# Wait values that guard the turning of the last two column sums at the start of the row sweep

A Trainium2 kernel in raw Bass, reviewed for correctness before it was run.

## The reference

~~~python
import numpy as np
import jax
import jax.numpy as jnp
def _softmax(x, axis=-1):
    return jax.nn.softmax(x, axis=axis)
def _gelu(x):
    return jax.nn.gelu(x, approximate=True)
def _silu(x):
    return jax.nn.silu(x)
def _sigmoid(x):
    return jax.nn.sigmoid(x)
def _layernorm(x, axis=-1, eps=1e-05):
    m = jnp.mean(x, axis=axis, keepdims=True)
    v = jnp.var(x, axis=axis, keepdims=True)
    return (x - m) / jnp.sqrt(v + eps)
def _scatter_add(tgt, idx, src, axis=0):
    return tgt.at[idx].add(src)
def _segment_sum(src, seg, n):
    return jax.ops.segment_sum(src, seg, n)
kernel_name = 'mk_adj_resnorm_d2_adj_r2_2e3fe5'
def setup_inputs(seed: int=0):
    np.random.seed(seed)
    _w = jnp.asarray
    def _rec_inputs():
        import jax
        import jax.numpy as jnp
        _gk = jax.random.key(seed)
        x = 0.0001732 + 1 * jax.random.normal(jax.random.fold_in(_gk, 1), (5120, 64), jnp.float32)
        _w = (1.0 + jnp.arange(5120, dtype=jnp.float32)) ** (-0.5)
        _w = _w / _w.mean()
        _pij = jnp.clip(0.003125 * _w[:, None] * _w[None, :], 0.0, 1.0)
        _a = jax.random.uniform(jax.random.fold_in(_gk, 2), (5120, 5120)) < _pij
        _af = _a.astype(jnp.float32)
        _af = _af * jax.random.uniform(jax.random.fold_in(_gk, 3), (5120, 5120), jnp.float32, 0.05, 0.02)
        adj = _af
        return (x, adj)
    x, adj = _rec_inputs()
    def _L0_gnn_setup():
        import jax, jax.numpy as jnp
        import numpy as np
        N_USERS = 2048
        N_ITEMS = 3072
        EMB = 64
        LN_EPS = 1e-05
        key = jax.random.key(seed)
        ks = jax.random.split(key, 10)
        N = N_USERS + N_ITEMS
        ego = jax.random.normal(ks[0], (N, EMB), jnp.float32)
        adj = (jax.random.uniform(ks[1], (N, N), jnp.float32) < 0.01).astype(jnp.float32) * 0.02
        xav = float(np.sqrt(6.0 / (EMB + EMB)))
        W_u = jax.random.uniform(ks[2], (EMB, EMB), jnp.float32, -xav, xav)
        W_i = jax.random.uniform(ks[3], (EMB, EMB), jnp.float32, -xav, xav)
        diag_u = jax.random.uniform(ks[4], (N_USERS,), jnp.float32, 0.99, 1.01)
        diag_i = jax.random.uniform(ks[5], (N_ITEMS,), jnp.float32, 0.99, 1.01)
        par_u = jax.random.uniform(ks[6], (2,), jnp.float32, 0.0, 0.99)
        par_i = jax.random.uniform(ks[7], (2,), jnp.float32, 0.0, 0.99)
        ln_gamma = jnp.ones((EMB,), jnp.float32)
        ln_beta = jnp.zeros((EMB,), jnp.float32)
        return {'ego_embeddings': ego, 'adj': adj, 'W_u': W_u, 'diag_u': diag_u, 'par_u': par_u, 'W_i': W_i, 'diag_i': diag_i, 'par_i': par_i, 'ln_gamma': ln_gamma, 'ln_beta': ln_beta}
    _L0_gnn_all = _L0_gnn_setup()
    _L0_gnn_in = {k: v for k, v in _L0_gnn_all.items() if k in ('W_u', 'diag_u', 'par_u', 'W_i', 'diag_i', 'par_i', 'ln_gamma', 'ln_beta')}
    del _L0_gnn_all
    def _L1_gnn_setup():
        import jax, jax.numpy as jnp
        import numpy as np
        N, F_IN, F_OUT, K = (8192, 64, 64, 3)
        key = jax.random.key(seed)
        k1, k2, k3, k4 = jax.random.split(key, 4)
        x = jax.random.normal(k1, (N, F_IN), dtype=jnp.float32)
        L_tilde = jax.random.normal(k2, (N, N), dtype=jnp.float32) / np.float32(np.sqrt(N))
        stdv = 1.0 / np.sqrt(F_OUT)
        weights = jax.random.uniform(k3, (K + 1, F_IN, F_OUT), dtype=jnp.float32, minval=-stdv, maxval=stdv)
        bias = jax.random.uniform(k4, (F_OUT,), dtype=jnp.float32, minval=-stdv, maxval=stdv)
        return {'x': x, 'L_tilde': L_tilde, 'weights': weights, 'bias': bias}
    _L1_gnn_all = _L1_gnn_setup()
    _L1_gnn_in = {k: v for k, v in _L1_gnn_all.items() if k in ('weights', 'bias')}
    del _L1_gnn_all
    return {'x': x, 'adj': adj, 'L0_gnn_W_u': _L0_gnn_in['W_u'], 'L0_gnn_diag_u': _L0_gnn_in['diag_u'], 'L0_gnn_par_u': _L0_gnn_in['par_u'], 'L0_gnn_W_i': _L0_gnn_in['W_i'], 'L0_gnn_diag_i': _L0_gnn_in['diag_i'], 'L0_gnn_par_i': _L0_gnn_in['par_i'], 'L0_gnn_ln_gamma': _L0_gnn_in['ln_gamma'], 'L0_gnn_ln_beta': _L0_gnn_in['ln_beta'], 'L1_gnn_weights': _L1_gnn_in['weights'], 'L1_gnn_bias': _L1_gnn_in['bias']}
def reference(x, adj, L0_gnn_W_u, L0_gnn_diag_u, L0_gnn_par_u, L0_gnn_W_i, L0_gnn_diag_i, L0_gnn_par_i, L0_gnn_ln_gamma, L0_gnn_ln_beta, L1_gnn_weights, L1_gnn_bias):
    import jax
    import jax.numpy as jnp
    def _L0_gnn_ref(ego_embeddings, adj, W_u, diag_u, par_u, W_i, diag_i, par_i, ln_gamma, ln_beta):
        import jax, jax.numpy as jnp
        import numpy as np
        N_USERS = 2048
        N_ITEMS = 3072
        EMB = 64
        LN_EPS = 1e-05
        nu = diag_u.shape[0]
        res = ego_embeddings
        ego_u = ego_embeddings[:nu]
        ego_i = ego_embeddings[nu:]
        u = par_u[0] * par_u[1] * (diag_u[:, None] * ego_u @ W_u) + ego_u
        i = par_i[0] * par_i[1] * (diag_i[:, None] * ego_i @ W_i) + ego_i
        e = jnp.concatenate([u, i], axis=0)
        h = adj @ (adj.T @ e)
        mu = jnp.mean(h, axis=-1, keepdims=True)
        var = jnp.var(h, axis=-1, keepdims=True)
        out = (h - mu) * jax.lax.rsqrt(var + LN_EPS) * ln_gamma + ln_beta + res
        return out
    def _L1_gnn_ref(x, L_tilde, weights, bias):
        import jax, jax.numpy as jnp
        import numpy as np
        N, F_IN, F_OUT, K = (8192, 64, 64, 3)
        T_prev = x
        out = T_prev @ weights[0]
        T_curr = L_tilde @ x
        out = out + T_curr @ weights[1]
        for k in range(2, K + 1):
            T_next = 2.0 * (L_tilde @ T_curr) - T_prev
            out = out + T_next @ weights[k]
            T_prev, T_curr = (T_curr, T_next)
        return out + bias
    x = _layernorm(x + _L0_gnn_ref(x, adj, L0_gnn_W_u, L0_gnn_diag_u, L0_gnn_par_u, L0_gnn_W_i, L0_gnn_diag_i, L0_gnn_par_i, L0_gnn_ln_gamma, L0_gnn_ln_beta), axis=-1)
    x = _layernorm(x + _L1_gnn_ref(x, adj, L1_gnn_weights, L1_gnn_bias), axis=-1)
    return x
_drawn_inputs = setup_inputs
def setup_inputs(seed=0):
    import zlib
    import numpy as np
    out = dict(_drawn_inputs(seed))
    spreads = {'L0_gnn_ln_gamma': (1.0, 0.2), 'L0_gnn_ln_beta': (0.0, 0.1)}
    factors = {'L0_gnn_diag_u': 8.0, 'L0_gnn_W_i': 6.07, 'L0_gnn_diag_i': 8.0}
    for name, (base, spread) in spreads.items():
        noise = np.random.default_rng([zlib.crc32(name.encode()), seed]).standard_normal(out[name].shape)
        drawn = base * np.exp(spread * noise) if base else spread * noise
        out[name] = jnp.asarray(drawn.astype(out[name].dtype))
    for name, factor in factors.items():
        out[name] = (out[name] * factor).astype(out[name].dtype)
    return out
~~~

## The kernel before

This version deadlocked:

~~~text
DeadlockException: Deadlock detected!
simulate(): machine quiescent with 8 timeline(s) still parked — deadlock:
  core 0 I-1495: parked on SemWait { wait: SyncWait { sync_type: semaphore, id: 127, ant_name: Some("col_ready"), wait_mode: sem_ge_imm, wait_value: Some(10), wait_reg: None }, receive_overhead_ns: 12 }
  core 0 I-3406: parked on SemWait { wait: SyncWait { sync_type: semaphore, id: 132, ant_name: Some("row_done"), wait_mode: sem_ge_imm, wait_value: Some(1), wait_reg: None }, receive_overhead_ns: 4 }
  core 0 I-393: parked on SemWait { wait: SyncWait { sync_type: semaphore, id: 130, ant_name: Some("blocks_used"), wait_mode: sem_ge_imm, wait_value: Some(1), wait_reg: None }, receive_overhead_ns: 0 }
  core 0 I-4063: parked on SemWait { wait: SyncWait { sync_type: semaphore, id: 126, ant_name: Some("col_turned"), wait_mode: sem_ge_imm, wait_value: Some(9), wait_reg: None }, receive_overhead_ns: 7 }
  core 0 I-4065: parked on DeviceAcquire { device: Engine { engine: DVE, component: WAIT_STAGE }, role: OTHER, parts: DeviceParts { mask: 65535, mode: 0 } }
  core 0 I-4067: parked on DeviceAcquire { device: Engine { engine: DVE, component: WAIT_STAGE }, role: OTHER, parts: DeviceParts { mask: 65535, mode: 0 } }
  core 0 I-5125: parked on SemWait { wait: SyncWait { sync_type: semaphore, id: 142, ant_name: Some("var_ready"), wait_mode: sem_ge_reg, wait_value: None, wait_reg: Some("Pool_tmp_5122") }, receive_overhead_ns: 35 }
[cut]
~~~

~~~python
import numpy as np
import concourse.bass as bass
import concourse.mybir as mybir
from concourse.alu_op_type import AluOpType as ALU
F32 = mybir.dt.float32
ACT = mybir.ActivationFunctionType
N, D = 5120, 64
USERS = 2048
P = 128
BLK = 512
SUB = BLK // P
NB = N // BLK
TILES = N // P
FUSED = 4
PLAIN = NB - FUSED
RING = NB
EPS = 1e-5
LO, HI = slice(0, D), slice(D, 2 * D)
def unit_of(s, i):
    return NB * s + (i if s % 2 == 0 else NB - 1 - i)
def row_of(u):
    return u // NB, (u % NB if (u // NB) % 2 == 0 else NB - 1 - u % NB)
UNITS = 4 * NB
def row_blocks(s, i):
    if s == 0 and i < PLAIN:
        return ([("single", j, LO, -1) for j in range(i, PLAIN)]
                + [("pair", j, None, unit_of(0, j)) for j in range(i)])
    if s == 0:
        return [("pair", j, None, unit_of(0, j)) for j in range(PLAIN)]
    if s == 1:
        return ([("single", j, HI, unit_of(0, j)) for j in range(min(PLAIN, i), i + 1)]
                + [("pair", j, None, unit_of(1, j)) for j in range(NB - 1, i, -1)])
    if s == 2:
        return ([("single", i, LO, unit_of(1, i))]
                + [("pair", j, None, unit_of(2, j)) for j in range(i)])
    js = list(range(NB - 1, i - 1, -1))
    if i == NB - 2:
        js.reverse()
    return [("single", j, HI, unit_of(2, j)) for j in js]
AHEAD = {NB: [(NB, 0), (NB, 1), (NB, 2), (NB + 1, 0), (NB + 1, 1), (NB + 1, 2)],
         2 * NB: [(2 * NB + 1, 0), (2 * NB + 2, 0)],
         3 * NB: [(3 * NB + 1, 0)]}
EARLY = [block for blocks in AHEAD.values() for block in blocks]
def sweep_order():
    for u in range(UNITS):
        row = row_blocks(*row_of(u))
        own = [m for m in range(len(row)) if (u, m) not in EARLY]
        work = [("block", *block) for block in AHEAD.get(u, [])]
        at_once = not work and row[own[0]][3] == u - 1
        work += [("block", u, m) for m in own]
        work.insert(0 if at_once else 1, ("turn", u, 0))
        yield from work
def has(kind, u):
    return any(b[0] == kind for b in row_blocks(*row_of(u)))
def stays(j):
    return j == NB - 1
def dve_sums(u):
    return row_of(u) != (3, 0)
def act_sums(u):
    s, i = row_of(u)
    return s > 0 or i >= PLAIN
def act_saves(u):
    return row_of(u)[0] < 3 and has("pair", u)
def upto(flag, u):
    return sum(flag(v) for v in range(u + 1))
def both(u):
    return has("single", u) and has("pair", u)
def projection(u):
    return u - NB
def projections_in(u):
    if u == 2 * NB:
        return [u - 2, u - 1]
    return [u - 2] if NB <= u - 2 < 2 * NB - 2 else []
LANES = 2
LEFT = (FUSED, FUSED + 1)
assert LEFT[-1] == PLAIN - 1
COLS = NB
LEFTS = NB // 2
LEFT_SPLIT = (2, 3)
LEFT_FIRST = ((0, 6, (0, 4)), (0, 7, (0, 4)), (0, 8, (0, 4)), (1, 9, (0, 2)))
LEFT_LAST = ((0, 9, (0, 4)), (1, 9, (2, 4)))
OTHERS = NB + LEFTS
SHIFT = len(LEFT_FIRST) - LEFTS
LAST_H = ((0, 1), (0, 2), (0, 3), (0, 4), (1, 1), (1, 2), (1, 3), (2, 1), (2, 2), (3, 1))
assert len(LAST_H) == NB
ALL_H = FUSED * NB
def left_of(k, q):
    n = 0 if k < LEFT_SPLIT[0] else 1
    return n, LEFT_SPLIT[n] * (q - 1) + k - n * LEFT_SPLIT[0], (0, SUB)
def h_before(i):
    return ZEROED + (FUSED - 1) * NB + i + 1
def by_pe(b):
    return b % 2 == 1
ZEROED = 2
class Steps:
    def __init__(self, eng, sem):
        self.eng, self.sem, self.base, self.n = eng, sem, 0, 0
    def link(self, ins):
        self.n += 1
        ins.then_inc(self.sem, 1)
        self.eng.wait_ge(self.sem, self.base + self.n)
def build(nc, a_nat, a_tr, x, xT, diag, rows, weights, out):
    from contextlib import ExitStack
    ctx = ExitStack()
    with ctx:
        def sb(name, shape):
            return ctx.enter_context(nc.sbuf_tensor(name, shape, F32))
        def sem(name):
            return ctx.enter_context(nc.semaphore(name))
        ring = sb("ring", [P, RING, SUB, BLK])
        kept = sb("kept", [P, NB, SUB, BLK])
        ops = sb("ops", [P, TILES, 2 * D])
        acc = sb("acc", [P, TILES, D])
        save = sb("save", [P, NB, BLK])
        sums = sb("sums", [P, 2, BLK])
        tmp = sb("tmp", [P, SUB, D])
        work = sb("work", [P, SUB, D])
        pfused = sb("pfused", [P, SUB, D])
        result = pfused
        feat = sb("feat", [P, BLK])
        ident = sb("ident", [P, P])
        w_pair = sb("w_pair", [P, 2 * D])
        w_z = sb("w_z", [P, 2 * D])
        w_w = sb("w_w", [P, 2 * D])
        rows_sb = sb("rows_sb", [P, 3 * D + 4])
        gamma_sb, beta_sb, bias_sb = (rows_sb[:, n * D:(n + 1) * D] for n in range(3))
        par_sb = rows_sb[:, 3 * D:]
        diag_sb, coef = sb("diag_sb", [P, TILES]), sb("coef", [P, 2])
        stats, mv = sb("stats", [P, SUB, 6]), sb("mv", [P, SUB, 2])
        veps, rstd, minus_half = sb("veps", [P, SUB]), sb("rstd", [P, SUB]), sb("minus_half", [P, SUB])
        xT_sb = save[:, 0:NB // 2, :].rearrange("p b c -> p (b c)")
        w_in = feat[:, 0:8 * D]
        w_ui, w_ii, w10_in, w32_in, w22_in, w33_in = (w_in[:, a * D:b * D] for a, b in (
            (0, 2), (2, 4), (4, 5), (5, 6), (6, 7), (7, 8)))
        bank = [ctx.enter_context(nc.psum_tensor(f"bank{n}", [P, BLK], F32)) for n in range(8)]
        PAIR_BANK, TURN_BANK, PROJ_BANK = 4, 6, 7
        LEFT_BANK = 2
        e_feat = feat[:, :].rearrange("p (k a f) -> p k a f", k=2, a=SUB)
        e_left = (e_feat[:, 0], e_feat[:, 1], work[:, :, :], e_feat[:, 0], e_feat[:, 1])
        def single_bank_of(u):
            return u % 4
        loaded = [sem(f"loaded{n}") for n in range(RING)]
        xT_in = [sem(f"xT_in{n}") for n in range(2)]
        x_in = [sem(f"x_in{n}") for n in range(2)]
        inputs_in = sem("inputs_in")
        weights_ready = sem("weights_ready")
        const_step = sem("const_step")
        xw_done = sem("xw_done")
        e_ready = sem("e_ready")
        others_used = sem("others_used")
        fused_done = sem("fused_done")
        slice_turned = sem("slice_turned")
        slice_kept = sem("slice_kept")
        block_kept = sem("block_kept")
        e_placed = sem("e_placed")
        col_out = sem("col_out")
        col_turned = sem("col_turned")
        col_ready = sem("col_ready")
        h_done = sem("h_done")
        h_saved = sem("h_saved")
        blocks_used = sem("blocks_used")
        singles_done = sem("singles_done")
        row_done = sem("row_done")
        sum_a, sum_d = sem("sum_a"), sem("sum_d")
        saved = sem("saved")
        row_turned = sem("row_turned")
        row_ready = sem("row_ready")
        pair_turned = sem("pair_turned")
        feat_ready = sem("feat_ready")
        proj_done = sem("proj_done")
        proj_used = sem("proj_used")
        var_ready, rstd_ready = sem("var_ready"), sem("rstd_ready")
        dve_step = sem("dve_step")
        result_ready = sem("result_ready")
        stored = sem("stored")
        block = ctx.enter_context(nc.Block())
        INPUTS = 3
        NORMS = 3 * NB
        GROUPS = TILES // SUB // 2
        def group_bank(g):
            return (4, 5, 6, 7, 3)[g]
        HALF = RING // 2
        def fused_slot(b):
            return b % HALF
        def fused_loads(q, b):
            return NB // HALF * q + b // HALF + 1
        def plain_place(b, first):
            return b + b // 2 + (0 if first else SHIFT)
        def left_place(k, first):
            return 3 * k + 2 + (0 if first else SHIFT)
        LAST_PLACES = tuple(OTHERS + SHIFT + n for n in range(len(LEFT_LAST)))
        def other_slot(g):
            return HALF + g % HALF
        def other_loads(q, g):
            return OTHERS // HALF * q + g // HALF + 1
        def others_count(q, g):
            return OTHERS * q + g + 1
        def turned_before(q, b):
            return NB // 2 * q + b // 2
        def turned_count(q, lane):
            return LANES * q + lane + 1
        G = LAST_PLACES[-1] + 1 - HALF
        FREED = (fused_slot(5), fused_slot(6), fused_slot(7), other_slot(G), other_slot(G + 1),
                 other_slot(G + 2), fused_slot(9), other_slot(G + 3), other_slot(G + 4), fused_slot(8))
        assert sorted(FREED) == list(range(RING))
        PARTS = (slice(0, 2 * SUB), slice(2 * SUB, TILES // 2))
        x_half = x.rearrange("p (h t) d -> p h t d", h=2)
        acc_half = acc[:, :, :].rearrange("p (h t) d -> p h t d", h=2)
        @block.sync
        def _(sp):
            def load(slot, src, slices=(0, SUB)):
                part = slice(*slices)
                sp.dma_start(ring[:, slot, part], src[:, part]).then_inc(loaded[slot], 16)
            def block_at(at):
                return a_nat[bass.ds(at, 1)].rearrange("o p (a c) -> p (o a) c", a=SUB)
            def wait_fused(q, b):
                if by_pe(b):
                    sp.wait_ge(slice_turned, SUB * (turned_before(q, b) + 1))
                else:
                    sp.wait_ge(block_kept, turned_before(q, b) + 1)
            def load_other(q, g, at, slices=(0, SUB)):
                if g >= HALF or not isinstance(q, int):
                    sp.wait_ge(others_used, others_count(q, g - HALF))
                load(other_slot(g), block_at(at), slices)
            def turn(q, first):
                for b in range(NB):
                    if b >= HALF:
                        wait_fused(q, b - HALF)
                    elif not first:
                        wait_fused(q - 1, b + NB - HALF)
                    load(fused_slot(b), block_at((q + PLAIN) * NB + b))
                    load_other(q, plain_place(b, first), q * NB + b)
                    k = b // 2
                    if b % 2 and not (first and k >= len(LEFT_FIRST)):
                        n, row, slices = LEFT_FIRST[k] if first else left_of(k, q)
                        load_other(q, left_place(k, first), LEFT[n] * NB + row, slices)
            sp.dma_start(w_in, weights).then_inc(inputs_in, 16)
            sp.dma_start(diag_sb[:, :], diag).then_inc(inputs_in, 16)
            sp.dma_start(rows_sb[:, :], rows.partition_broadcast(P)).then_inc(inputs_in, 16)
            for n, part in enumerate(PARTS):
                nodes = slice(part.start * P, part.stop * P)
                sp.dma_start(xT_sb[:, nodes], xT[:, nodes]).then_inc(xT_in[n], 16)
                sp.dma_start(acc_half[:, :, part], x_half[:, :, part]).then_inc(x_in[n], 16)
            turn(0, True)
            with sp.Fori(1, FUSED) as q:
                turn(q, False)
            for g, (n, row, slices) in zip(LAST_PLACES, LEFT_LAST):
                load_other(FUSED - 1, g, LEFT[n] * NB + row, slices)
            gone = []
            counted = 0
            for what, u, m in sweep_order():
                i, row = row_of(u)[1], row_blocks(*row_of(u))
                j = row[m][1]
                if what == "turn" or stays(j):
                    continue
                n = len(gone)
                slot = FREED[n % RING]
                if n >= RING:
                    sp.wait_ge(*gone[n - RING])
                elif slot < HALF:
                    wait_fused(FUSED - 1, HALF + slot)
                else:
                    sp.wait_ge(others_used, others_count(FUSED - 1, G + (slot - other_slot(G)) % HALF))
                load(slot, a_tr[i * NB + j].rearrange("p (a c) -> p a c", a=SUB))
                if m == len(row) - 1:
                    gone.append((row_done, u + 1))
                elif both(u) and row[m][0] == "single" and row[m + 1][0] == "pair":
                    gone.append((singles_done, upto(both, u)))
                else:
                    counted += 1
                    gone.append((blocks_used, counted))
        @block.tensor
        def _(pe):
            def single(into, lhs, rhs, first=True, last=True, slices=(0, SUB)):
                for a in range(*slices):
                    ins = nc.tensor.matmul(bank[into][LO if a % 2 == 0 else HI, :], lhs(a), rhs(a),
                                           start=first and a < 2, stop=last and a >= 2)
                return ins
            def transposes(into, src):
                for a in range(SUB):
                    ins = nc.tensor.transpose(bank[into][:, a * P:(a + 1) * P], src(a), ident[:, :])
                return ins
            pe.wait_ge(inputs_in, 16 * INPUTS)
            for g in range(GROUPS):
                if g * SUB in (PARTS[0].start, PARTS[1].start):
                    pe.wait_ge(xT_in[g > 0], 16)
                for a in range(SUB):
                    t = SUB * g + a
                    ins = nc.tensor.matmul(bank[group_bank(g)][:, a * P:(a + 1) * P],
                                           xT_sb[:, t * P:(t + 1) * P], w_ui if t * P < USERS else w_ii,
                                           start=True, stop=True)
                ins.then_inc(xw_done, 1)
            def column_block(slot, loads, into, operand, start, stop, slices=(0, SUB)):
                pe.wait_ge(loaded[slot], 16 * loads)
                return single(into, operand, lambda a: ring[:, slot, a, :], start, stop, slices)
            def e_rows(b):
                return lambda a: ops[:, SUB * b + a, HI]
            def turn_column(out, lane):
                pe.wait_ge(col_out, out)
                transposes(TURN_BANK + lane, lambda a: sums[:, lane, a * P:(a + 1) * P]).then_inc(col_turned, 1)
            def add_h(q, b, into=PAIR_BANK):
                if b == 0:
                    pe.wait_ge(col_ready, turned_count(q, 0) + 1)
                if by_pe(b):
                    pe.wait_ge(slice_kept, SUB * (turned_before(q, b) + 1))
                else:
                    pe.wait_ge(block_kept, turned_before(q, b) + 1)
                pe.wait_ge(h_saved, ZEROED + NB * q + b - 1)
                single(into + b % 2, lambda a: pfused[:, a, :],
                       lambda a: kept[:, b, a, :]).then_inc(h_done, 1)
            def turn_block(q, b, slices, first):
                for k in slices:
                    before = SUB * turned_before(q, b) + k
                    if not (first and before < 2):
                        pe.wait_ge(slice_kept, before - 1)
                    transposes(TURN_BANK + k % 2, lambda a: ring[:, fused_slot(b), a, k * P:(k + 1) * P]
                               ).then_inc(slice_turned, 1)
            def turn(q, first):
                for b in range(NB):
                    if first and b in (0, 1, 2, 4):
                        pe.wait_ge(e_ready, {0: 1, 1: 4, 2: 8, 4: 2 * GROUPS}[b])
                    if first and b == 1:
                        pe.wait_ge(const_step, 3)
                    if b == 0 and not first:
                        pe.wait_ge(col_out, LANES * q)
                    for lane in range(LANES):
                        if lane == 0:
                            slot, loads = fused_slot(b), fused_loads(q, b)
                        else:
                            g = plain_place(b, first)
                            slot, loads = other_slot(g), other_loads(q, g)
                        ins = column_block(slot, loads, lane, e_rows(b), b == 0, b == NB - 1)
                        if lane:
                            ins.then_inc(others_used, 1)
                        elif b == NB - 1:
                            ins.then_inc(fused_done, 1)
                        if b == 0 and not first:
                            if lane == 0:
                                pe.wait_ge(slice_kept, SUB * turned_before(q, 0))
                            turn_column(LANES * q, lane)
                        if b and lane == 0 and not first:
                            add_h(q - 1, b - 1)
                        if b and by_pe(b - 1):
                            if b == 2 and lane == 0 and not first:
                                pe.wait_ge(col_ready, LANES * q + 1)
                            turn_block(q, b - 1, (2 * lane, 2 * lane + 1), first)
                    k = b // 2
                    if b % 2 and first and k < len(LEFT_FIRST):
                        n, row, slices = LEFT_FIRST[k]
                        g = left_place(k, first)
                        column_block(other_slot(g), other_loads(q, g), LEFT_BANK + n, e_rows(row),
                                     n not in (m for m, _, _ in LEFT_FIRST[:k]), False, slices
                                     ).then_inc(others_used, 1)
                    elif b % 2 and not first:
                        n = left_of(k, 1)[0]
                        g = left_place(k, first)
                        pe.wait_ge(e_placed, LEFTS * (q - 1) + k + 1)
                        column_block(other_slot(g), other_loads(q, g), LEFT_BANK + n,
                                     lambda a: e_left[k][:, a, :], False, False).then_inc(others_used, 1)
                if not first:
                    add_h(q - 1, NB - 1)
                turn_block(q, NB - 1, range(SUB), first)
            turn(0, True)
            with pe.Fori(1, FUSED) as q:
                turn(q, False)
            pe.wait_ge(slice_kept, SUB * ALL_H // 2)
            for lane in range(LANES):
                n, row, slices = LEFT_LAST[lane]
                g = LAST_PLACES[lane]
                column_block(other_slot(g), other_loads(FUSED - 1, g), LEFT_BANK + n, e_rows(row),
                             False, True, slices).then_inc(others_used, 1)
                turn_column(LANES * FUSED, lane)
            state = {"n": 0, "ready": 0}
            def need_row(u):
                if u + 1 > state["ready"]:
                    pe.wait_ge(row_ready, u + 1)
                    state["ready"] = u + 1
            def turn_last(u):
                if u == 0:
                    for lane in range(LANES):
                        pe.wait_ge(col_ready, COLS - LANES + lane + 2)
                        turn_column(COLS - LANES + lane + 1, lane)
                    return
                v = u - 1
                into = single_bank_of(v)
                pe.wait_ge(sum_d, upto(dve_sums, v))
                if upto(act_sums, v):
                    pe.wait_ge(sum_a, upto(act_sums, v))
                if v < 2 * NB:
                    ins = transposes(into, lambda a: sums[:, v % 2, a * P:(a + 1) * P])
                else:
                    if v == 2 * NB:
                        pe.wait_ge(weights_ready, 1)
                    for a in range(SUB):
                        ins = nc.tensor.matmul(bank[into][:, a * P:(a + 1) * P],
                                               sums[:, v % 2, a * P:(a + 1) * P],
                                               (w_z if v < 3 * NB else w_w)[:, :], start=True, stop=True)
                ins.then_inc(row_turned, 1)
            def project_turn(v):
                w, i = projection(v), row_of(v)[1]
                need_row(v)
                if w:
                    pe.wait_ge(feat_ready, w)
                else:
                    pe.wait_ge(h_saved, ZEROED + ALL_H)
                transposes(TURN_BANK, lambda a: ops[:, SUB * i + a, :]).then_inc(pair_turned, 1)
            def project(v):
                w = projection(v)
                if w == 0:
                    pe.wait_ge(weights_ready, 1)
                pe.wait_ge(feat_ready, w + 1)
                if w:
                    pe.wait_ge(proj_used, w)
                else:
                    pe.wait_ge(h_saved, ZEROED + ALL_H)
                for a in range(SUB):
                    ins = nc.tensor.matmul(bank[PROJ_BANK][:, a * P:(a + 1) * P], feat[:, a * P:(a + 1) * P],
                                           w_pair[:, :], start=True, stop=True)
                ins.then_inc(proj_done, 1)
            begun, project_now = set(), []
            for what, u, m in sweep_order():
                s, i = row_of(u)
                row = row_blocks(s, i)
                if what == "turn":
                    turn_last(u)
                    project_now = projections_in(u)
                    for v in project_now[:-1]:
                        project_turn(v)
                        project(v)
                    if project_now:
                        project_turn(project_now[-1])
                    continue
                kind, j, half, need = row[m]
                singles = [m for m, b in enumerate(row) if b[0] == "single"]
                pairs = [m for m, b in enumerate(row) if b[0] == "pair"]
                if u not in begun:
                    begun.add(u)
                    if u >= 4:
                        need_row(u - 4)
                    else:
                        pe.wait_ge(col_out, LANES * FUSED if u < LEFT_BANK else COLS)
                if pairs and m == pairs[0]:
                    before = [v for v in range(u) if v % 2 == u % 2 and has("pair", v)]
                    if before:
                        pe.wait_ge(sum_d, upto(dve_sums, before[-1]))
                        pe.wait_ge(saved, upto(act_saves, before[-1]))
                    else:
                        pe.wait_ge(h_saved, ZEROED + (FUSED - 1) * NB)
                if need >= 0:
                    need_row(need)
                if s == 0 and kind == "single":
                    pe.wait_ge(col_ready, COLS + 1 - min(LEFT[-1] - j, 2))
                if stays(j):
                    block_of = lambda a: kept[:, i, a, :]
                else:
                    slot, times = FREED[state["n"] % RING], state["n"] // RING
                    if slot < HALF:
                        before = fused_loads(FUSED - 1, HALF + slot)
                    else:
                        before = other_loads(FUSED - 1, G + (slot - other_slot(G)) % HALF)
                    pe.wait_ge(loaded[slot], 16 * (before + times + 1))
                    block_of = lambda a: ring[:, slot, a, :]
                    state["n"] += 1
                if kind == "single":
                    ins = single(single_bank_of(u), lambda a: ops[:, SUB * j + a, half], block_of,
                                 m == singles[0], m == singles[-1])
                else:
                    for a in range(SUB):
                        ins = nc.tensor.matmul(bank[PAIR_BANK + u % 2][:, :], ops[:, SUB * j + a, :],
                                               block_of(a), start=m == pairs[0] and a == 0,
                                               stop=m == pairs[-1] and a == SUB - 1)
                if m == len(row) - 1:
                    ins.then_inc(row_done, 1)
                elif both(u) and m == singles[-1]:
                    ins.then_inc(singles_done, 1)
                elif not stays(j):
                    ins.then_inc(blocks_used, 1)
                if (u, m) in LAST_H:
                    b = LAST_H.index((u, m))
                    if b == 0:
                        pe.wait_ge(col_ready, COLS + 1)
                    add_h(FUSED - 1, b, TURN_BANK)
                if project_now:
                    project(project_now[-1])
                    project_now = []
            turn_last(UNITS)
        @block.scalar
        def _(act):
            def copy(to, src):
                return nc.scalar.activation(to, src, ACT.Copy)
            def column_out(lane, done, at, turned, from_bank=0):
                act.wait_ge(done, at)
                if turned is not None:
                    act.wait_ge(col_turned, turned)
                copy(sums[:, lane, :], bank[from_bank + lane][:, :]).then_inc(col_out, 1)
            def keep(q, b):
                for k in range(SUB):
                    act.wait_ge(slice_turned, SUB * turned_before(q, b) + k + 1)
                    copy(kept[:, b, k, :], bank[TURN_BANK + k % 2][:, :]).then_inc(slice_kept, 1)
            def place_e(q, k):
                row = left_of(k, q)[1]
                copy(e_left[k], ops[:, bass.ds(SUB * row, SUB), HI]).then_inc(e_placed, 1)
            def turn(q, first):
                if not first:
                    for k in range(3):
                        place_e(q, k)
                for b in range(NB - 1):
                    if by_pe(b):
                        keep(q, b)
                        if b in (1, 3) and not first:
                            place_e(q, 3 + b // 2)
                for lane, (done, at) in enumerate((
                        (fused_done, q + 1), (others_used, others_count(q, plain_place(NB - 1, first))))):
                    column_out(lane, done, at, None if first else turned_count(q - 1, lane))
                keep(q, NB - 1)
            turn(0, True)
            act.wait_ge(e_ready, 2 * GROUPS)
            act.wait_ge(weights_ready, 1)
            with act.Fori(1, FUSED) as q:
                turn(q, False)
            for n in range(len(LEFT)):
                column_out(n, others_used, others_count(FUSED - 1, LAST_PLACES[n]), turned_count(FUSED - 1, n), LEFT_BANK)
            def feats(u):
                for v in projections_in(u):
                    w = projection(v)
                    act.wait_ge(pair_turned, w + 1)
                    if w:
                        act.wait_ge(proj_done, w)
                    copy(feat[:, :], bank[TURN_BANK][:, :]).then_inc(feat_ready, 1)
            def store(v):
                i = row_of(v)[1]
                act.wait_ge(result_ready, v - 3 * NB + 1)
                act.dma_start(out[:, SUB * i:SUB * (i + 1), :], result[:, :, :]).then_inc(stored, 16)
            for u in range(UNITS):
                s, i = row_of(u)
                feats(u)
                if u >= 3 * NB + 2:
                    store(u - 2)
                if both(u):
                    act.wait_ge(singles_done, upto(both, u))
                else:
                    act.wait_ge(row_done, u + 1)
                if u < 2:
                    act.wait_ge(col_turned, COLS)
                else:
                    act.wait_ge(row_turned, u - 1)
                single_bank, pair_bank = bank[single_bank_of(u)], bank[PAIR_BANK + u % 2]
                into = sums[:, u % 2, :]
                if act_sums(u):
                    if s == 0:
                        act.wait_ge(h_saved, h_before(i))
                        ins = copy(into[HI], save[HI, i, :])
                    elif s == 1:
                        ins = copy(into[LO], single_bank[LO, :])
                    elif s == 2:
                        ins = copy(into[HI], single_bank[HI, :])
                    elif i:
                        ins = copy(into[LO], single_bank[LO, :])
                    else:
                        ins = copy(into, single_bank[:, :])
                    ins.then_inc(sum_a, 1)
                if act_saves(u):
                    act.wait_ge(row_done, u + 1)
                    act.wait_ge(sum_d, upto(dve_sums, u))
                    if upto(act_sums, u):
                        act.wait_ge(sum_a, upto(act_sums, u))
                    half = LO if s == 1 else HI
                    copy(save[half, i, :], pair_bank[half, :]).then_inc(saved, 1)
            store(UNITS - 2)
            store(UNITS - 1)
            act.wait_ge(stored, 16 * NB)
        @block.vector
        def _(dve):
            steps = Steps(dve, dve_step)
            link = steps.link
            add = lambda to, a, b: nc.vector.tensor_tensor(to, a, b, ALU.add)
            mul = lambda to, a, b: nc.vector.tensor_tensor(to, a, b, ALU.mult)
            def over_rows(v, n=SUB):
                return v.unsqueeze(1).to_broadcast([P, n, D])
            dve.wait_ge(inputs_in, 16 * INPUTS)
            mul(coef[:, 0:1], par_sb[:, 0:1], par_sb[:, 1:2])
            link(mul(coef[:, 1:2], par_sb[:, 2:3], par_sb[:, 3:4]))
            for n, part in enumerate((diag_sb[:, 0:USERS // P], diag_sb[:, USERS // P:])):
                ins = nc.vector.tensor_scalar(part, part, coef[:, n:n + 1], None, ALU.mult)
            link(ins)
            for g in range(GROUPS):
                if g * SUB in (PARTS[0].start, PARTS[1].start):
                    dve.wait_ge(x_in[g > 0], 16)
                dve.wait_ge(xw_done, g + 1)
                for n in range(2):
                    at = SUB * (g + GROUPS * n)
                    part = slice(at, at + SUB)
                    product = bank[group_bank(g)][:, :].rearrange("p (a f) -> p a f", f=2 * D)
                    link(mul(work[:, :, :], product[:, :, (LO, HI)[n]],
                             diag_sb[:, part].unsqueeze(2).to_broadcast([P, SUB, D])))
                    add(ops[:, part, HI], work[:, :, :], acc[:, part, :]).then_inc(e_ready, 1)
                    dve.wait_ge(e_ready, 2 * g + n + 1)
            nc.vector.scalar_tensor_tensor(acc[:, :, :], acc[:, :, :], 2.0, over_rows(beta_sb, TILES),
                                           ALU.mult, ALU.add).then_inc(col_ready, 1)
            dve.wait_ge(const_step, 3)
            for half in (LO, HI):
                nc.vector.tensor_tensor(w_pair[:, half], w10_in, w32_in, ALU.subtract)
                nc.vector.tensor_scalar(w_w[:, half], w33_in, 2.0, None, ALU.mult)
            nc.vector.tensor_scalar(w_z[:, HI], w22_in, 2.0, None, ALU.mult)
            add(w_z[:, LO], ident[:, LO], ident[:, HI]).then_inc(weights_ready, 1)
            def halves(n):
                v = bank[n][:, :].rearrange("p (a f) -> p a f", f=2 * D)
                return v[:, :, LO], v[:, :, HI]
            def fold_column(count, lane, col, fused):
                dve.wait_ge(col_turned, count)
                low, high = halves(TURN_BANK + lane)
                link(nc.vector.tensor_copy(tmp[:, :, :], high))
                if fused:
                    add(pfused[:, :, :], low, tmp[:, :, :])
                add(ops[:, bass.ds(SUB * col, SUB), LO], low, tmp[:, :, :]).then_inc(col_ready, 1)
                dve.wait_ge(col_ready, count + 1)
            def fold_first(q):
                fold_column(turned_count(q, 0), 0, PLAIN + q, True)
                fold_column(turned_count(q, 1), 1, q, False)
            def save_h(q, b, source=PAIR_BANK):
                dve.wait_ge(h_done, NB * q + b + 1)
                dve.wait_ge(h_saved, ZEROED + NB * q + b)
                add(save[:, b, :], bank[source + b % 2][:, :], save[:, b, :]).then_inc(h_saved, 1)
            def turn_squares(q, b, rows):
                src = ring[:, fused_slot(b)].rearrange("p a (k c) -> p a k c", c=P)
                dst = kept[:, b].rearrange("p k (a c) -> p a k c", c=P)
                dve.wait_ge(loaded[fused_slot(b)], 16 * fused_loads(q, b))
                for r in rows:
                    for c in range(P // 32):
                        part_r, part_c = slice(32 * r, 32 * r + 32), slice(32 * c, 32 * c + 32)
                        ins = nc.vector.transpose(dst[part_c, :, :, part_r], src[part_r, :, :, part_c])
                return ins
            def finish_squares(q, b, first):
                dve.wait_ge(others_used, others_count(q, plain_place(b, first)))
                turn_squares(q, b, (2, 3)).then_inc(block_kept, 1)
            def turn(q, first):
                for b in range(NB):
                    if b == 0 and not first:
                        fold_first(q - 1)
                        turn_squares(q - 1, NB - 2, (2, 3)).then_inc(block_kept, 1)
                    if b and not first:
                        save_h(q - 1, b - 1)
                    if b % 2:
                        turn_squares(q, b - 1, (0, 1))
                    elif b:
                        finish_squares(q, b - 2, first)
                if not first:
                    save_h(q - 1, NB - 1)
            turn(0, True)
            done, per = steps.n, LANES
            with dve.Fori(1, FUSED) as q:
                steps.base, steps.n = done + per * (q - 1), 0
                turn(q, False)
                assert steps.n == per
            steps.base, steps.n = 0, done + per * (FUSED - 1)
            fold_first(FUSED - 1)
            finish_squares(FUSED - 1, NB - 2, False)
            for n, col in enumerate(LEFT):
                fold_column(COLS - 1 + n, n, col, False)
            norms = 0
            def norm(to, src):
                nonlocal norms
                norms += 1
                for a in range(SUB):
                    ins = nc.vector.bn_stats(stats[:, a, :], src[:, a, :])
                link(ins)
                for a in range(SUB):
                    ins = nc.vector.bn_aggr(mv[:, a, :], stats[:, a, :])
                link(ins)
                nc.vector.tensor_scalar(veps[:, :], mv[:, :, 1], EPS, None, ALU.add).then_inc(var_ready, 1)
                dve.wait_ge(rstd_ready, norms)
                for a in range(SUB):
                    ins = nc.vector.tensor_scalar(to[:, a, :], src[:, a, :], mv[:, a, 0:1], rstd[:, a:a + 1],
                                                  ALU.subtract, ALU.mult)
                return ins
            def use_projection(v):
                w, i = projection(v), row_of(v)[1]
                rows = slice(SUB * i, SUB * (i + 1))
                dve.wait_ge(proj_done, w + 1)
                link(add(acc[:, rows, :], halves(PROJ_BANK)[0], over_rows(bias_sb)))
                add(acc[:, rows, :], acc[:, rows, :], ops[:, rows, HI]).then_inc(proj_used, 1)
                dve.wait_ge(proj_used, w + 1)
            for u in range(UNITS):
                s, i = row_of(u)
                rows = slice(SUB * i, SUB * (i + 1))
                for b in range(NB):
                    if LAST_H[b][0] == u:
                        save_h(FUSED - 1, b, TURN_BANK)
                if both(u):
                    dve.wait_ge(singles_done, upto(both, u))
                else:
                    dve.wait_ge(row_done, u + 1)
                if u < 2:
                    dve.wait_ge(col_turned, COLS)
                else:
                    dve.wait_ge(row_turned, u - 1)
                single_bank, pair_bank = bank[single_bank_of(u)], bank[PAIR_BANK + u % 2]
                into = sums[:, u % 2, :]
                if dve_sums(u):
                    end = (LO, HI, LO, HI)[s]
                    part = slice(0, P) if s == 0 and i < PLAIN else end
                    if s == 0:
                        dve.wait_ge(h_saved, h_before(i))
                        found = True
                        first = pair_bank[LO, :] if i >= PLAIN else single_bank[:, :]
                    else:
                        found = (s == 1 and i > 0) or (s == 2 and i < NB - 1) or s == 3
                        first = single_bank[part, :]
                        if found:
                            dve.wait_ge(saved, upto(act_saves, unit_of(s - 1, i)))
                    if found:
                        ins = add(into[part], first, save[part, i, :])
                    else:
                        ins = nc.vector.tensor_copy(into[part], first)
                    if both(u):
                        link(ins)
                        dve.wait_ge(row_done, u + 1)
                        ins = add(into[end], pair_bank[end, :], into[end])
                    ins.then_inc(sum_d, 1)
                dve.wait_ge(row_turned, u + 1)
                low, high = halves(single_bank_of(u))
                t0, sum_of = ops[:, rows, HI], acc[:, rows, :]
                if s < 2:
                    link(nc.vector.tensor_copy(tmp[:, :, :], high))
                if s == 0:
                    v = work[:, :, :]
                    link(add(v, low, tmp[:, :, :]))
                    link(norm(v, v))
                    link(mul(v, v, over_rows(gamma_sb)))
                    link(add(v, v, sum_of))
                    norm(t0, v).then_inc(row_ready, 1)
                elif s == 1:
                    add(ops[:, rows, LO], low, tmp[:, :, :]).then_inc(row_ready, 1)
                elif s == 2:
                    add(sum_of, high, sum_of)
                    nc.vector.scalar_tensor_tensor(t0, low, 2.0, t0, ALU.mult, ALU.subtract
                                                   ).then_inc(row_ready, 1)
                else:
                    add(work[:, :, :], high, sum_of).then_inc(row_ready, 1)
                    if u > 3 * NB:
                        dve.wait_ge(stored, 16 * (u - 3 * NB))
                dve.wait_ge(row_ready, u + 1)
                if s == 3:
                    norm(result, work).then_inc(result_ready, 1)
                    dve.wait_ge(result_ready, u - 3 * NB + 1)
                for v in projections_in(u + 1):
                    use_projection(v)
        @block.gpsimd
        def _(pool):
            nc.gpsimd.memset(minus_half[:, :], -0.5).then_inc(const_step, 1)
            nc.gpsimd.memset(ident[:, :], 0.0).then_inc(const_step, 1)
            pool.wait_ge(const_step, 2)
            nc.gpsimd.affine_select(out=ident[:, :], in_=ident[:, :], compare_op=ALU.not_equal, fill=1.0,
                                    base=0, pattern=[[-1, P]], channel_multiplier=1).then_inc(const_step, 1)
            pool.wait_ge(xw_done, GROUPS)
            for part in (slice(0, NB // 2), slice(NB // 2, NB)):
                nc.gpsimd.memset(save[:, part, :], 0.0).then_inc(h_saved, 1)
            with pool.Fori(0, NORMS) as n:
                pool.wait_ge(var_ready, n + 1)
                nc.gpsimd.tensor_tensor(rstd[:, :], veps[:, :], minus_half[:, :], ALU.pow).then_inc(rstd_ready, 1)
def kernel(x, adj, L0_gnn_W_u, L0_gnn_diag_u, L0_gnn_par_u, L0_gnn_W_i, L0_gnn_diag_i, L0_gnn_par_i,
           L0_gnn_ln_gamma, L0_gnn_ln_beta, L1_gnn_weights, L1_gnn_bias):
    import concourse.bacc as bacc
    from concourse.bass_utils import run_bass_kernel_spmd
    nc = bacc.Bacc("TRN2", target_bir_lowering=False, num_devices=1, dynamic_dma_scratch_size=1024)
    lay = np.ascontiguousarray
    x, adj, W_u, W_i, W = (np.asarray(v) for v in (x, adj, L0_gnn_W_u, L0_gnn_W_i, L1_gnn_weights))
    none = np.zeros_like(W_u)
    def blocks(m):
        return lay(m.reshape(NB, SUB, P, NB, BLK).transpose(3, 0, 2, 1, 4)).reshape(NB * NB, P, SUB * BLK)
    def by_partition(v):
        return lay(v.reshape(-1, P).T)
    arrays = {
        "a_nat": blocks(adj), "a_tr": blocks(adj.T),
        "x": lay(x.reshape(TILES, P, D).transpose(1, 0, 2)), "xT": lay(x.reshape(2, N // 2, D).transpose(0, 2, 1)).reshape(P, N // 2),
        "diag": by_partition(np.concatenate([L0_gnn_diag_u, L0_gnn_diag_i])),
        "rows": np.concatenate([L0_gnn_ln_gamma, L0_gnn_ln_beta, L1_gnn_bias, L0_gnn_par_u, L0_gnn_par_i]),
        "weights": lay(np.concatenate([np.concatenate(over) for over in (
            (W_u, none), (none, W_i), (W_i, none), (none, W_i), (W[1], W[0]), (W[3], W[2]), (W[2], W[2]), (W[3], W[3]))], axis=1)),
    }
    t = {name: nc.dram_tensor(name, a.shape, F32, kind="ExternalInput").ap() for name, a in arrays.items()}
    out = nc.dram_tensor("out", (P, TILES, D), F32, kind="ExternalOutput").ap()
    build(nc, t["a_nat"], t["a_tr"], t["x"], t["xT"], t["diag"], t["rows"], t["weights"], out)
    r = run_bass_kernel_spmd(nc, [arrays], core_ids=[0])
    return lay(r.results[0]["out"].transpose(1, 0, 2)).reshape(N, D)
~~~

## The change

The first phase builds `A.T @ e` column by column. It copies each finished column sum into `sums`, transposes it on the tensor engine into a turn bank, and lets the vector engine fold it into `ops`. The last two columns (`LEFT`, blocks 4 and 5) are turned by `turn_last(0)` as the row sweep opens. The edit makes the tensor engine wait there for the previous fold out of the same turn bank, with the count written through `turned_count` as elsewhere in the kernel.

~~~diff
--- before.py
+++ after.py
@@ -377,9 +377,9 @@
                     state["ready"] = u + 1
             def turn_last(u):
                 if u == 0:
                     for lane in range(LANES):
-                        pe.wait_ge(col_ready, COLS - LANES + lane + 2)
+                        pe.wait_ge(col_ready, turned_count(FUSED - 1, lane) + 1)
                         turn_column(COLS - LANES + lane + 1, lane)
                     return
                 v = u - 1
                 into = single_bank_of(v)
~~~

## The check

The check is the build for the chip, then a run in the instruction-level simulator with its race detector on. The run must end, and the outputs must be finite and agree with the reference within bounds. The ways it can end:

A. it passes
B. a data race: two accesses to the same memory (SBUF, PSUM or DRAM) that nothing orders, a PSUM bank conflict among them
C. a semaphore race: a wait that different increments can meet, or an increment or clear that is not ordered with a wait and can change what the wait sees
D. deadlock or hang: instructions wait on each other for ever, whether the build finds the cycle, the simulator stops, or the run times out
E. NaN or inf turns up in an output or on the way
F. wrong values: finite, but they differ from the reference by more than the check allows
G. a read of memory that was never written or still holds another tile's data, or an access out of bounds
H. the build refuses the kernel: no space, an operand or instruction that the hardware rules do not allow, or a check of the builder such as low-precision accumulation
I. the chip stops the program with an error

## The review, before the run

**The changed wait.** `col_ready` is incremented only by the vector engine. It gets 1 from the `acc` preparation, then 1 per `fold_column`. The four `fold_first` calls bring it to 9, and the two `LEFT` folds to 10 and 11.

Before the `LEFT` transposes, bank 6 was last read by `fold_column(turned_count(3, 0) = 7, ...)`, which leaves `col_ready` at 8. Bank 7 was last read by the fold for count 8, which leaves 9. The new wait gives 7+1 = 8 for lane 0 and 8+1 = 9 for lane 1, exactly the folds that free those banks.

The old values 10 and 11 needed the folds that consume these same transposes. That matches the dump: one wait on `col_ready` ≥ 10, another on `col_turned` ≥ 9.

**Other users of banks 6 and 7.** The scalar engine's `keep(3, 9)` reads them. The tensor engine passes `pe.wait_ge(slice_kept, SUB * ALL_H // 2)` = 80 beforehand, and 20 blocks of 4 slices make 80. `add_h(FUSED - 1, 0, TURN_BANK)` writes bank 6 only after `col_ready` ≥ 11, so both `LEFT` folds have finished reading.

**`sums` and `col_out`.** Four turns give 8 and the two `LEFT` copies give 9 and 10. `turn_column(COLS - LANES + lane + 1, lane)` waits for 9 and 10. Each copy into `sums[:, n]` waits for `col_turned` ≥ 7+n, so the earlier transpose has read the buffer. Units 0 and 1 overwrite `sums` only after `col_turned` ≥ 10.

**`others_used`.** Turn 0 gives 14, the next three turns 15 each, and the last pair 2, which is 61. `others_count(3, 14)` and `others_count(3, 15)` are 60 and 61.

**What now runs for the first time after the stall.**
- `LAST_H`: the `h_saved` waits run from 31 to 40. The add for block b needs the save of block b-2. The vector engine performs saves 0–3, 4–6, 7–8 and 9 at units 0, 1, 2 and 3. Each unit's turn comes at or before index 1 of its sweep, so no cycle forms.
- Ring: the first ten slots are `FREED`, with prior loads of 8 on fused slots, 13 on slot 5 and 12 on slots 6–9. These match `fused_loads` and `other_loads`. Later loads wait on the release of the use ten earlier, and both engines walk `sweep_order` with the same classification.
- Turn order: units 0, 11 and 21 turn first because their first own block has need `u - 1`. Units 20 and 30 start with an early block that needs only rows 18 and 28. No block needs a row whose turn comes later.
- Projections: ten are used. Unit 20 handles 18 and 19 in order, and `feat_ready`, `proj_done` and `proj_used` alternate without a cycle.
- Single banks rotate by four behind `need_row(u - 4)`. Pair banks are guarded by `sum_d` and `saved`. Where ACT and DVE read one bank together they take different halves, hence different quadrants; the PSUM skill page allows that.
- Stores: unit u waits for the store of u-1, which ACT issues after its own unit u without needing DVE to finish u. The final count is 160.
- Pool: 20 + 10 norms equal `NORMS` = 30.

**PSUM starts.** `single` starts a=0 on partitions 0–63 and a=1 on 64–127. The zero regions do not overlap, and the split row 9 of column 5 starts and stops correctly.

**Numerics.** All data is fp32. `w_pair`, `w_z` and `w_w` expand to the recurrence: (W0-W2), (W1-W3), 2·W2 and 2·W3. The two halves of `save` carry the pair products that the next pass needs.

**Least trusted place.** `turn_squares` is not touched. Its source walks blocks as (a, k) and its destination as (k, a). `kept[c, k, a·128+r]` must equal `ring[r, a, k·128+c]`, so the result depends on how a four-dimensional `nc.vector.transpose` pairs its blocks. A wrong pairing would raise nothing and give wrong values. The surrounding split between PE and DVE looks long settled, so this stays a residual doubt.

Chances: A 76%, B 5%, C 2%, D 6%, E 1%, F 8%, G 1%, H 0.5%, I 0.5%.

Forecast: A

## The result

The version passed the check.

## Why

The earlier run decides most of this. It stopped with one timeline on `col_ready` at 10 and one on `col_turned` at 9. The only change since is the wait value in `turn_last(0)`, and the run now ends with agreeing values.

**The old cycle, in code order.** On the tensor engine, `turn_last(0)` first waits on `col_ready`, then issues `turn_column`, which raises `col_turned`. On the vector engine, `fold_column(COLS - 1 + n, n, col, False)` first waits on `col_turned`, at 9 for n = 0, then raises `col_ready` from 9 to 10. The old lane 0 value was 10 - 2 + 0 + 2 = 10. The tensor engine therefore waited for a fold whose own transpose stood behind that wait.

**The new value is the one that frees the bank.** `col_ready` gets 1 from the `acc` preparation and 1 per fold, so fold number c leaves c + 1. Bank 6 was last read by fold 7 and bank 7 by fold 8. `turned_count(FUSED - 1, lane) + 1` gives 8 and 9.

**The wait is still needed.** `turn_column` waits for `col_out` at 9 or 10. Those copies wait for `col_turned` at 7 or 8, which shows that the transpose finished, not that the vector engine has read its result. A value one smaller would let the transpose overwrite a turn bank whose fold nothing has waited for. For lane 0, 9 would only be stricter, since fold 8 depends on a transpose already issued; 10 is the lane 0 value of the earlier run, which deadlocked. The other variants are not run.

**The other readers of these banks are closed.**
- The scalar engine reads banks 6 and 7 in `keep`. `pe.wait_ge(slice_kept, SUB * ALL_H // 2)` waits for 80, and four turns of five blocks of four slices make 80.
- The last H products reuse banks 6 and 7. Their first product comes after `pe.wait_ge(col_ready, COLS + 1)`, that is 11, when both `LEFT` folds have finished reading.
- Units 0 and 1 overwrite `sums` only after `col_turned` reaches `COLS`, so the last two transposes have read it.

**Consumers of the folded columns.** Row-sweep singles wait for `COLS + 1 - min(LEFT[-1] - j, 2)`: 9 for j up to 3, 10 for j = 4 and 11 for j = 5. Those are the counts after the folds of columns 3, 4 and 5. By the first single with j = 4 the tensor engine has also passed `pe.wait_ge(col_ready, COLS + 1)`, which stands after the second block of row 0, so in this order the 10 and 11 repeat what that wait already ensures.

**The saving of H.** `add_h` for block b of the last turn needs `h_saved` at 31 + b, and 32 is reached before the row sweep. Block 2 is the first that needs a save made inside it.

**What is not settled.** The earlier run stopped before the first row was done, so the pass is the only run that shows the whole row sweep. It shows that the sweep's waits hold in this schedule; it does not prove each of them necessary. The margin of the numerical agreement is not shown.

## On a chip

No chip run is shown. The kernel lets the scalar and vector engines read the two 64-partition halves of one PSUM bank at the same time; the PSUM skill page reports different quadrants of a bank as clean on trn2, but this schedule was not tried there. How closely the chip's fp32 matmul and the GpSimd `pow` follow the simulator is left open by everything shown.

## The review in hindsight

The deciding step was right: it counted `col_ready` fold by fold, found 8 and 9 as the values that free banks 6 and 7, and explained the `col_ready` and `col_turned` values in the dump. It then traced the code that the deadlock had kept from running.

There is one real flaw, in the place it trusted least. It says of `turn_squares`, "Its source walks blocks as (a, k) and its destination as (k, a)". The code reads `dst = kept[:, b].rearrange("p k (a c) -> p a k c", c=P)`, so the destination view is also in (a, k) order. Element by element, `dst[c, a, k, r]` is `kept[c, k, a*128+r]` and `src[r, a, k, c]` is `ring[r, a, k*128+c]`, which is the mapping the review itself asked for. The right-hand side of that rearrange would have shown without a run that both views have the same order; that the instruction pairs its blocks in that order rests on the pass. Instead it was put aside because the split "looks long settled", which no line supports. The review names wrong values as what a wrong pairing would give, but does not say how much of the 8% this doubt carried.

## What to carry to other kernels

When a wait protects a buffer that is about to be overwritten, count the semaphore up to the last reader of the old contents. A value that includes the reader of the new contents closes a cycle, and a value one short leaves the old reader unprotected by that wait.
After a deadlock is repaired, review everything behind the stall as new code, because the stopped run says nothing about it.
When a transpose or copy goes through rearranged views, write out one element's address on both sides from the final axis order of each view.
